# Bidirectional Mamba with sequence-routed experts, then windowed attention with token-routed experts

A Trainium2 kernel in raw Bass, and a series of changes to it. Each change is traced through the code, then its result is given.

The Mamba scan of the first layer runs in 8 steps of 512 tokens, 4 per direction, with 16 states each, so the state index N goes from 0 to 127. For each state the tensor engine spreads a B row and a C row over the partitions in PSUM, the scalar engine copies B to `b_sb` and computes `decay`, the GPSIMD engine forms `drive`, and the vector engine scans and multiplies by C. The tensor engine then accumulates `hc` in the Y banks, `gate_y` multiplies the sum by `z_s` into `yg`, and `finish` projects it through the shared side bank. `ORDER` fixes the tensor engine's sequence, and `READERS` fixes the sequence of the other engines, with each side event moved behind its state. All ordering between engines comes from waits on counted semaphores, with rings of two to four slots between producer and consumer.

## The inputs

The reference program's inputs, by name, type and shape:

~~~text
L0_attn_x: float32 [8, 256, 128]
L0_attn_norm_g: float32 [128]
L0_attn_norm_b: float32 [128]
L0_attn_f_Win: float32 [512, 128]
L0_attn_f_convw: float32 [256, 1, 4]
L0_attn_f_convb: float32 [256]
L0_attn_f_Wx: float32 [40, 256]
L0_attn_f_Wdt: float32 [256, 8]
L0_attn_f_bdt: float32 [256]
L0_attn_f_Alog: float32 [256, 16]
L0_attn_f_D: float32 [256]
L0_attn_f_Wout: float32 [128, 256]
L0_attn_b_Win: float32 [512, 128]
L0_attn_b_convw: float32 [256, 1, 4]
L0_attn_b_convb: float32 [256]
L0_attn_b_Wx: float32 [40, 256]
L0_attn_b_Wdt: float32 [256, 8]
L0_attn_b_bdt: float32 [256]
L0_attn_b_Alog: float32 [256, 16]
L0_attn_b_D: float32 [256]
L0_attn_b_Wout: float32 [128, 256]
L0_ffn_W1: float32 [8, 128, 512]
L0_ffn_b1: float32 [8, 512]
L0_ffn_W2: float32 [8, 512, 128]
L0_ffn_b2: float32 [8, 128]
L0_ffn_Wr: float32 [128, 8]
L0_ffn_br: float32 [8]
L0_ffn_gamma: float32 [128]
L0_ffn_beta: float32 [128]
L1_attn_norm1_w: float32 [128]
L1_attn_norm2_w: float32 [128]
L1_attn_g_wq: float32 [128, 128]
L1_attn_g_kv_down: float32 [128, 32]
L1_attn_g_k_up: float32 [32, 32]
L1_attn_g_v_up: float32 [32, 32]
L1_attn_g_wo: float32 [128, 128]
L1_attn_l_wq: float32 [128, 128]
L1_attn_l_wk: float32 [128, 32]
L1_attn_l_wv: float32 [128, 32]
L1_attn_l_wo: float32 [128, 128]
L1_ffn_Wg: float32 [128, 8]
L1_ffn_W1: float32 [8, 128, 512]
L1_ffn_W2: float32 [8, 512, 128]
~~~

## The kernel

This version passes the check below. Parts that the changes do not touch are left out, as marked.

~~~python
from contextlib import ExitStack
import concourse.bass as bass
from concourse import mybir
from concourse.bass import ds
F32 = mybir.dt.float32
BF16 = mybir.dt.bfloat16
F16 = mybir.dt.float16
U32 = mybir.dt.uint32
ALU = mybir.AluOpType
ACT = mybir.ActivationFunctionType
AX = mybir.AxisListType
P = 128
D = 128
SEQS, SEQ = 8, 256
TOK = SEQS * SEQ
TILES = TOK // P
INNER = 256
HALVES = INNER // P
STATES = 16
RANK = 8
TAPS = 4
LN_EPS = 1e-5
RMS_EPS = 1e-6
EXPERTS = 8
HIDDEN = 512
CHUNKS = HIDDEN // P
HEADS, KV, HD = 16, 4, 8
GROUP = HEADS // KV
LAT = 32
WINDOW = 32
VW = 32
CAP = SEQ // EXPERTS
COLS = 512
PAIRS = TOK // COLS
STEPS = 2 * PAIRS
ALL = STEPS * STATES
UNITS = 2 * HALVES
DEEP = 3
C_BANKS = 4
PAIRS0 = 2 * SEQS
GROUPS = 2 * SEQS // 2
GT = TILES // 4
QH, KH = GT * HEADS, GT * KV
RING = 4
NPAR = TAPS + 3 + STATES
XROWS = 3 * 2 * STATES + RANK
DT_ROW = 3 * 2 * STATES
PACK = HIDDEN + CHUNKS + HIDDEN
PACK1 = 2 * HIDDEN
R_BASE = 1
MASKED = -30000.0
SIGNALS = [
# ... lines 53 to 72 left out
def timeline():
    def events(words):
        names = [word.rstrip("0123456789") for word in words.split()]
        return [(name, *(int(c) for c in word[len(name):])) for name, word in zip(names, words.split())]
# ... lines 77 to 82 left out
    for p in range(PAIRS0):
        if p + 1 < PAIRS0:
            order.append(("up", p + 1))
        order += events(tensor.get(p, "")) + [("down", p)]
        readers += [("down", p)] + events(others.get(p, ""))
    start = len(order)
    for g in range(STEPS):
        slots = {}
        if g:
            slots[4] = ("finish", g - 1)
        if g + 1 < STEPS:
            slots.update({0: ("u", g + 1, 0), 2: ("u", g + 1, 1), 5: ("z", g + 1, 0), 6: ("z", g + 1, 1), 8: ("x", g + 1),
                          9: ("mid", g + 1), 10: ("dt", g + 1, 0), 12: ("dt", g + 1, 1)})
        for j in range(STATES):
            order.append(("spread", g * STATES + j))
            if j in slots:
                order.append(slots[j])
            order.append(("state", g * STATES + j))
    order.append(("end",))
    order.append(("finish", STEPS - 1))
    rest = [ev for ev in order[start:] if ev[0] != "spread"]
    k = 0
    while k + 1 < len(rest):
        if rest[k][0] != "state" and rest[k + 1][0] == "state":
            rest[k], rest[k + 1] = rest[k + 1], rest[k]
            k += 1
        k += 1
    return order, readers + rest
ORDER, READERS = timeline()
STAGE = {kind: {ev: n for n, ev in enumerate(ev for ev in (ORDER if kind == "T" else READERS) if ev[0] == kind)}
         for kind in "ASBCT"}
SIDE = {ev: n for n, ev in enumerate(ev for ev in ORDER if ev[0] in ("gate", "u", "z", "x", "dt", "finish"))}
def attention_timeline():
    slots = {}
    def put(at, *ev):
        slots.setdefault(at, []).append(ev)
# ... lines 119 to 139 left out
BLOCKS = ((0, 0), (1, 1), (0, 1))
UNITS1 = 2 * SEQS * len(BLOCKS) * KV // 2
AT_ORDER, AT_READERS = attention_timeline()
FILL = AT_READERS[:AT_READERS.index(("unit", 0))]
assert set(FILL) == set(AT_ORDER[:len(FILL)])
AT_ORDER, AT_READERS = AT_ORDER[len(FILL):], AT_READERS[len(FILL):]
FILL_AT = {e: FILL[2 * (e - 1):2 * e if e < EXPERTS - 1 else None] for e in range(1, EXPERTS)}
TURN = {ev: n for n, ev in enumerate(ev for ev in FILL + AT_ORDER if ev[0] in ("turn", "back"))}
PREP = {ev: n for n, ev in enumerate(ev for ev in FILL + AT_ORDER if ev[0] in ("T", "L", "Q", "K", "O1", "O2"))}
def build(nc, a, out):
    with ExitStack() as ctx:
        def sb(name, shape, dt=F32):
            return ctx.enter_context(nc.sbuf_tensor(name, shape, dt))
        sem = {name: ctx.enter_context(nc.semaphore(name)) for name in SIGNALS}
        ps = ctx.enter_context(nc.psum_tensor("ps", [P, 8, 512], F32))
# ... lines 155 to 168 left out
        spread_w = sb("spread", [96, 2 * STATES], BF16)
        spreadf = sb("spreadf", [96, 2 * STATES])
        negA = sb("negA", [P, 2, HALVES, STATES])
        l0 = ExitStack()
        def sb(name, shape, dt=F32):
            return l0.enter_context(nc.sbuf_tensor(name, shape, dt))
        w_in = sb("w_in", [P, 2, 2 * INNER])
        w_x = sb("w_x", [P, 2, HALVES, XROWS])
        w_dt = sb("w_dt", [P, 2, INNER])
        u_raw = sb("u_raw", [P, HALVES, COLS])
        conv = sb("conv", [P, HALVES, COLS])
        w_out = sb("w_out", [P, 2, HALVES, D])
        u_s = sb("u_s", [P, 2, HALVES, COLS])
        z_s = sb("z_s", [P, 2, HALVES, COLS])
        dt = sb("dt", [P, 2, HALVES, COLS])
        dtu = sb("dtu", [P, 2, HALVES, COLS])
        dt_a = sb("dt_a", [P, COLS])
        dt_b = sb("dt_b", [P, COLS])
        dtr = sb("dtr", [P, COLS])
        bc = sb("bc", [96, 2, COLS], BF16)
        bc_rest = sb("bc_rest", [96, COLS])
        bc_mid = sb("bc_mid", [96, COLS], BF16)
        b_sb = sb("b_sb", [P, DEEP, COLS])
        w_r = sb("w_r", [P, EXPERTS])
        br = sb("br", [SEQS, EXPERTS])
        b2 = sb("b2", [EXPERTS, D])
        gb = sb("gb", [P, 2, D])
        small = sb("small", [SEQS, 16, EXPERTS])
        iota8 = sb("iota8", [SEQS, EXPERTS])
        pooled = sb("pooled", [P, SEQS])
        index = sb("index", [SEQS, EXPERTS], U32)
        ones8 = sb("ones8", [SEQS, P])
        cwT = sb("cwT", [EXPERTS, SEQS])
        wdiag = sb("wdiag", [SEQS, SEQS, 2])
        cw = sb("cw", [P, 2 * SEQS])
        seqstat = sb("seqstat", [P, 2, 4, 2])
        e0 = ExitStack()
        wbuf = e0.enter_context(nc.sbuf_tensor("wbuf", [P, RING, PACK], F32))
        hT = e0.enter_context(nc.sbuf_tensor("hT", [P, 2, CHUNKS, SEQ], F32))
        e0.close()
        drive = sb("drive", [P, DEEP * HALVES, COLS])
        decay = sb("decay", [P, DEEP * HALVES, COLS])
        h = sb("h", [P, UNITS, COLS])
        hc = sb("hc", [P, DEEP * HALVES, COLS])
        yg = sb("yg", [P, HALVES, COLS])
        l0.close()
        def sb(name, shape, dt=F32):
            return ctx.enter_context(nc.sbuf_tensor(name, shape, dt))
        rope = sb("rope", [P, 2, 2, 2 * D])
        rope_k = sb("rope_k", [P, 2, 2, GT * KV * HD])
# ... lines 219 to 237 left out
        v_ring = sb("v_ring", [P, 2, GT, KV, VW])
        avT = sb("avT", [P, 2, COLS])
        den = sb("den", [P, 2, HEADS])
        latT = sb("latT", [LAT, TOK])
        route = sb("route", [P, 6, TILES, EXPERTS])
        rstat = sb("rstat", [P, 4, TILES])
        mask16 = sb("mask16", [P, TILES, EXPERTS], F16)
        slot = sb("slot", [P, TILES, EXPERTS, CAP])
        slotT = sb("slotT", [P, 2, TILES, P])
        xe = sb("xe", [P, SEQS, EXPERTS, CAP])
        eo = slot[:].rearrange("p t e c -> p (t e c)")[:, 0:SEQS * 2 * D].rearrange("p (b s d) -> p b s d", b=SEQS, s=2)
        probs = sb("probs", [P, 3, KV, COLS])
        wbuf1 = sb("wbuf1", [P, RING, PACK1])
        hT1 = probs[:].rearrange("p n g c -> p (n g c)")[:, 0:2 * CHUNKS * SEQ].rearrange("p (r c n) -> p r c n", r=2, c=CHUNKS)
        heads = moe
        B_BANK, C_BANK, Y_BANK, SIDE_BANK = 0, 1, 5, 7
        PREP_BANK, TURN_BANK, AV_BANK = 6, 7, 4
        BACK_BANK = TURN_BANK
        side = ps[:, SIDE_BANK, :]
        block = ctx.enter_context(nc.Block())
        def after(eng, name, count):
            if not (isinstance(count, int) and count <= 0):
                eng.wait_ge(sem[name], count)
        def seqs(t):
            return t.rearrange("p (b t) -> p b t", t=SEQ)
        @block.sync
        def _(sp):
            for k in range(4):
                rows = slice(4 * k, 4 * k + 4)
                sp.dma_start(x_sb[:, rows], a["x"].rearrange("(t p) d -> p t d", p=P)[:, rows]) \
                    .then_inc(sem[f"x_loaded{k}"], 16)
            sp.dma_start(ident[:], a["ident"]).then_inc(sem["consts_loaded"], 16)
            sp.dma_start(cols[:], a["cols"]).then_inc(sem["consts_loaded"], 16)
            sp.dma_start(par[:], a["par"]).then_inc(sem["consts_loaded"], 16)
# ... lines 272 to 282 left out
            for p in range(PAIRS0):
                after(sp, "e0_down", p - RING + 1)
                e = sp.value_load(index[p // 2:p // 2 + 1, p % 2:p % 2 + 1], min_val=0, max_val=EXPERTS - 1)
                sp.dma_start(wbuf[:, p % RING], a["pack0"][ds(e, 1)].rearrange("e p n -> p (e n)")) \
                    .then_inc(sem[f"expert_loaded{p % RING}"], 16)
            sp.wait_ge(sem["side_free"], SIDE["dt", STEPS - 1, 1] + 1)
            for dst, name in ((rope, "rope"), (rope_k, "rope_k"), (masks, "masks"), (ident16, "ident16"), (w_q, "w_q"), (w_kvd, "w_kvd"),
                              (w_kvu, "w_kvu"), (w_kv, "w_kv"), (w_o, "w_o"), (w_g, "w_g"), (tri, "tri")):
# ... lines 291 to 302 left out
        def _(pool):
            pool.memset(halfc[:], -0.5).then_inc(sem["halfconst"], 1)
            pool.memset(ones8[:], 1.0).then_inc(sem["halfconst"], 1)
            pool.wait_ge(sem["halfconst"], 2)
            def rstd(use):
                after(pool, "var_done", use + 1)
                pool.tensor_tensor(stat[:, 3], stat[:, 2], halfc[:], ALU.pow).then_inc(sem["pow_done"], 1)
            def drive_state(N):
                for half in range(HALVES):
                    after(pool, "b_copied", N + 1)
                    after(pool, "scan_done", 2 * (N - DEEP) + half + 1)
                    pool.tensor_tensor(drive[:, 2 * (N % DEEP) + half], dtu[:, N // STATES % 2, half], b_sb[:, N % DEEP], ALU.mult) \
                        .then_inc(sem["drive_ready"], 1)
            for ev in READERS:
                if ev[0] == "B":
                    rows = slice(4 * ev[2], 4 * ev[2] + 4)
                    pool.wait_ge(sem["ln_var"], STAGE["B"][ev] + 1)
                    pool.tensor_tensor(stat[:, 3, rows], stat[:, 2, rows], halfc[:, rows], ALU.pow).then_inc(sem["ln_pow"], 1)
                elif ev[0] == "state":
                    N = ev[1]
                    if N == 0:
                        pool.wait_ge(sem["dtu_ready"], HALVES)
                        drive_state(0)
                        drive_state(1)
                    if N + 2 < ALL:
                        if (N + 2) % STATES == 0:
                            pool.wait_ge(sem["dtu_ready"], HALVES * ((N + 2) // STATES + 1))
                        drive_state(N + 2)
                elif ev[0] == "dt":
                    _, g, half = ev
                    n = HALVES * g + half
                    pool.wait_ge(sem["dt_ready"], n + 1)
                    pool.wait_ge(sem["u_ready"], g + 1)
                    after(pool, "drive_ready", STATES * HALVES * (g - 1))
                    pool.tensor_tensor(dtu[:, g % 2, half], dt[:, g % 2, half], u_s[:, g % 2, half], ALU.mult) \
                        .then_inc(sem["dtu_ready"], 1)
                elif ev[0] == "down" and ev[1] % 2:
                    b = ev[1] // 2
                    pool.wait_ge(sem["ln0_var"], b + 1)
                    pool.tensor_tensor(seqstat[:, b % 2, 3], seqstat[:, b % 2, 2], halfc[:, 0:2], ALU.pow) \
                        .then_inc(sem["ln0_pow"], 1)
            rstd(0)
            pool.wait_ge(sem["normed"], 1)
            pool.memset(v_ring[:], 0.0).then_inc(sem["ones_ready"], 1)
            pool.wait_ge(sem["ones_ready"], 1)
            pool.memset(v_ring[:, :, :, :, HD:HD + 1], 1.0).then_inc(sem["ones_ready"], 1)
            for ev in FILL + AT_READERS:
                if ev[0] == "rms":
                    rows = slice(GT * (ev[1] % 4), GT * (ev[1] % 4 + 1))
                    pool.wait_ge(sem["rms_var"], ev[1] + 1)
                    pool.tensor_tensor(stat[:, 3, rows], stat[:, 2, rows], halfc[:, rows], ALU.pow).then_inc(sem["rms_pow"], 1)
        @block.scalar
        def _(act):
            act.preload_act_table_set("natural_log_exp_and_others")
            def norm_part(ev):
# ... lines 358 to 362 left out
                elif kind == "T":
                    act.wait_ge(sem["ln_turned"], STAGE["T"][ev] + 1)
                    if use == 0:
                        act.activation(xnT[:, toks], ps[:, k], ACT.Copy).then_inc(sem["ln_copied"], 1)
                    else:
                        act.activation(xmT[:, toks], ps[:, 6], ACT.Identity,
                                       scale=cols[:, 0:1], bias=cols[:, 1:2]).then_inc(sem["ln_copied"], 1)
            def gelu(p):
                after(act, "e0_down", p - 1)
                for c in range(CHUNKS):
                    act.wait_ge(sem["e0_up"], 2 * p + c // 2 + 1)
                    act.activation(hT[:, p % 2, c], ps[:, 2 * (p % 2) + c // 2, (c % 2) * SEQ:(c % 2 + 1) * SEQ], ACT.Gelu,
                                   bias=wbuf[:, p % RING, HIDDEN + c:HIDDEN + c + 1]).then_inc(sem["e0_gelu"], 1)
            def side_part(ev):
# ... lines 377 to 379 left out
                if kind == "u":
                    after(act, "conv_tap", 3 * (HALVES * (g - 1) + half + 1))
                    after(act, "u_ready", g)
                    act.activation(u_raw[:, half], side, ACT.Copy).then_inc(sem["u_copied"], 1)
                    act.activation(conv[:, half], side, ACT.Identity, scale=par[:, dr, half, TAPS - 1:TAPS],
                                   bias=par[:, dr, half, TAPS:TAPS + 1]).then_inc(sem["side_free"], 1)
                elif kind == "z" and half == 0:
                    after(act, "gated", HALVES * (g - 1))
                    act.activation(z_s[:, g % 2, 0], side, ACT.Copy).then_inc(sem["side_free"], 1)
                elif kind == "z":
                    act.activation(z_s[:, g % 2, 1], side, ACT.Silu).then_inc(sem["side_free"], 1)
                    act.wait_ge(sem["side_free"], SIDE["z", g, 0] + 1)
                    act.activation(z_s[:, g % 2, 0], z_s[:, g % 2, 0], ACT.Silu).then_inc(sem["z_ready"], 1)
                    act.wait_ge(sem["conv_tap"], 3 * HALVES * (g + 1))
                    act.activation(u_s[:, g % 2], conv[:], ACT.Silu).then_inc(sem["u_ready"], 1)
                    if g:
                        act.preload_act_table_set("natural_log_exp_and_others")
                elif kind == "x":
                    act.activation(dtr[DT_ROW:DT_ROW + RANK], ps[DT_ROW:DT_ROW + RANK, SIDE_BANK], ACT.Copy) \
                        .then_inc(sem["dtr_ready"], 1)
                    after(act, "c_spread", STATES * (g - 1))
                    act.activation(bc[:, g % 2], ps[0:96, SIDE_BANK], ACT.Copy).then_inc(sem["hi_ready"], 1)
                else:
                    n = HALVES * g + half
# ... lines 404 to 410 left out
                    act.activation(dt_a[:], dt_a[:], ACT.Exp, scale=-1.0).then_inc(sem["dt_exp"], 1)
                    act.wait_ge(sem["dt_exp"], n + 1)
                    act.activation(dt_a[:], dt_a[:], ACT.Ln, bias=1.0).then_inc(sem["dt_ln"], 1)
            def mid(g):
                act.wait_ge(sem["side_free"], SIDE["x", g] + 1)
                after(act, "bc_ready", g)
                act.activation(bc_mid[:], bc_rest[:], ACT.Copy).then_inc(sem["mid_ready"], 1)
            def copy_b(N):
                after(act, "b_spread", N + 1)
                after(act, "drive_ready", 2 * (N - DEEP) + 2)
                act.activation(b_sb[:, N % DEEP], ps[:, B_BANK], ACT.Copy).then_inc(sem["b_copied"], 1)
            def state(N):
                g, j = N // STATES, N % STATES
                lo = 0 if g >= PAIRS else 1
                if j == 0:
                    act.wait_ge(sem["dt_ready"], HALVES * (g + 1))
                    act.wait_ge(sem["a_ready"], 1)
                if N == 0:
                    act.wait_ge(sem["ln0_added"], SEQS)
                    copy_b(0)
                    copy_b(1)
                for half in range(HALVES):
                    turned = N - PAIRS * STATES
                    if N == 0:
                        act.wait_ge(sem["zero_cols"], 1)
                    elif 0 <= turned < DEEP:
                        act.wait_ge(sem["zero_cols"], 2 + 2 * turned + half)
                    after(act, "scan_done", 2 * (N - DEEP) + half + 1)
                    act.activation(seqs(decay[:, 2 * (N % DEEP) + half])[:, :, lo:lo + SEQ - 1],
                                   seqs(dt[:, g % 2, half])[:, :, lo:lo + SEQ - 1],
                                   ACT.Exp, scale=negA[:, g // PAIRS, half, j:j + 1]).then_inc(sem["decay_ready"], 1)
                    if half == 0 and N + 2 < ALL:
                        copy_b(N + 2)
            def gate():
                act.wait_ge(sem["gate_step"], 2)
                act.activation(small[:, 2], small[:, 1], ACT.Exp).then_inc(sem["gate_act"], 1)
                act.wait_ge(sem["gate_step"], 6)
                act.activation(small[:, 9, 0:1], small[:, 8, 0:1], ACT.Exp).then_inc(sem["gate_act"], 1)
            for ev in READERS:
                if ev[0] == "state":
                    state(ev[1])
                elif ev[0] in ("u", "z", "x", "dt"):
                    side_part(ev)
                elif ev[0] in "ASBCT":
                    norm_part(ev)
                elif ev[0] == "mid":
                    mid(ev[1])
                elif ev == ("gate", 0):
                    gate()
# ... lines 460 to 468 left out
            for k in range(4):
                act.wait_ge(sem["turned"], k + 1)
                act.activation(xnT[:, k * 512:(k + 1) * 512], ps[:, k], ACT.Copy).then_inc(sem["turned_copied"], 1)
            act.wait_ge(sem["r_dve"], R_BASE + 2)
            act.activation(route[:, 1], route[:, 0], ACT.Exp).then_inc(sem["r_act"], 1)
# ... lines 474 to 477 left out
            def prepare(ev):
# ... lines 479 to 492 left out
                elif kind == "L":
                    act.wait_ge(sem["prep_ready"], PREP[ev] + 1)
                    act.activation(latT[:, cols_k], ps[0:LAT, PREP_BANK], ACT.Copy).then_inc(sem["prep_free"], 1)
                elif kind == "K":
                    act.wait_ge(sem["prep_ready"], PREP[ev] + 1)
                    act.wait_ge(sem["ones_ready"], 2)
                    after(act, "av_done", 2 * len(BLOCKS) * (G - 1))
                    act.activation(v_ring[:, r, :, :, 0:HD],
                                   ps[:, PREP_BANK, 0:GT * 2 * KV * HD].rearrange("p (t c) -> p t c", t=GT)[:, :, KV * HD:]
                                   .rearrange("p t (g d) -> p t g d", d=HD), ACT.Copy).then_inc(sem["v_ready"], 1)
                elif kind == "sqr":
                    act.wait_ge(sem["roped"], G + 1)
# ... lines 505 to 512 left out
                elif kind == "split":
                    act.wait_ge(sem["qk_normed"], G + 1)
                    if G >= 2:
                        act.wait_ge(sem["turn_q"], TURN["turn", 2 * G - 3, 2] + 1)
                    act.activation(qs[:, r, :, 0:2], qk[:, r, 0:QH].unsqueeze(2).broadcast_to([P, QH, 2, HD]), ACT.Copy) \
                        .then_inc(sem["qk_hi"], 1)
                    act.activation(ks[:, r, :, 0::2], qk[:, r, QH:].unsqueeze(2).broadcast_to([P, KH, 2, HD]), ACT.Copy) \
                        .then_inc(sem["qk_hi"], 1)
                elif kind == "O1":
                    act.wait_ge(sem["prep_ready"], PREP[ev] + 1)
                    act.activation(xmT[:, cols_k], ps[:, PREP_BANK], ACT.Copy).then_inc(sem["prep_free"], 1)
            for e in range(EXPERTS):
                for c in range(CHUNKS):
# ... lines 526 to 550 left out
            def copy_av(n):
                act.wait_ge(sem["av_done"], 3 * (n // 2) + (3 if n % 2 else 1))
                if n >= 2:
                    act.wait_ge(sem["turn_q"], TURN["back", n - 2] + 1)
                act.activation(avT[:, n % 2], ps[:, AV_BANK + n % 2], ACT.Copy).then_inc(sem["av_copied"], 1)
            for ev in AT_READERS:
                if ev[0] == "unit":
# ... lines 558 to 563 left out
        def _(dve):
            def setup():
                dve.wait_ge(sem["consts_loaded"], 48)
                dve.tensor_tensor(spreadf[:], ident[0:96, 0:32], ident[0:96, 32:64], ALU.add).then_inc(sem["spread_ready"], 1)
                dve.wait_ge(sem["spread_ready"], 1)
                dve.tensor_tensor(spread_w[:], spreadf[:], ident[0:96, 64:96], ALU.add).then_inc(sem["spread_ready"], 1)
                for dr in range(2):
                    for half in range(HALVES):
                        dve.tensor_scalar(diagD[:, dr, half], ident[:], par[:, dr, half, TAPS + 2:TAPS + 3], None,
                                          ALU.mult).then_inc(sem["diag_ready"], 1)
                dve.wait_ge(sem["a_exp"], 1)
                dve.tensor_scalar(negA[:], negA[:], -1.0, None, ALU.mult).then_inc(sem["a_ready"], 1)
            def bcast(t):
                return t.unsqueeze(2).broadcast_to([P, TILES, D])
# ... lines 578 to 597 left out
                def over(t):
                    return t.unsqueeze(2).broadcast_to([P, 4, D])
# ... lines 600 to 624 left out
            def side_part(ev):
# ... lines 626 to 641 left out
                elif kind == "x":
                    dve.wait_ge(sem["hi_ready"], g + 1)
                    dve.tensor_tensor(bc_rest[:], ps[0:96, SIDE_BANK], bc[:, g % 2], ALU.subtract) \
                        .then_inc(sem["side_free"], 1)
                elif kind == "mid":
                    dve.wait_ge(sem["mid_ready"], g + 1)
                    dve.tensor_copy(bc[32:64, g % 2], bc_mid[32:64]).then_inc(sem["bc_part"], 1)
                    dve.tensor_tensor(bc[64:96, g % 2], bc_rest[64:96], bc_mid[64:96], ALU.subtract) \
                        .then_inc(sem["bc_ready"], 1)
                elif kind == "dt":
                    dve.wait_ge(sem["dt_ln"], HALVES * g + half + 1)
                    after(dve, "decay_ready", STATES * HALVES * (g - 1))
                    dve.tensor_tensor(dt[:, g % 2, half], dt_a[:], dt_b[:], ALU.add).then_inc(sem["dt_ready"], 1)
            def scan(N, half):
                q = 2 * N + half
                k = 2 * (N % 2) + half
                dve.wait_ge(sem["decay_ready"], q + 1)
                dve.wait_ge(sem["drive_ready"], q + 1)
                after(dve, "hc_ready", q - UNITS + 1)
                turn = slice(None, None, -1) if N // STATES >= PAIRS else slice(None)
                dve.tensor_tensor_scan(h[:, k, turn], decay[:, 2 * (N % DEEP) + half, turn], drive[:, 2 * (N % DEEP) + half, turn], 0.0,
                                       ALU.mult, ALU.add).then_inc(sem["scan_done"], 1)
            def times_c(N, half):
                q = 2 * N + half
                k = 2 * (N % 2) + half
                dve.wait_ge(sem["scan_done"], q + 1)
                dve.wait_ge(sem["c_spread"], N + 1)
                after(dve, "y_added", q - DEEP * HALVES + 1)
                dve.tensor_tensor(hc[:, 2 * (N % DEEP) + half], h[:, k], ps[:, C_BANK + N % C_BANKS], ALU.mult).then_inc(sem["hc_ready"], 1)
            def zero_boundary(slots, col):
                dve.memset(decay[:, slots].rearrange("p k (b t) -> p k b t", t=SEQ)[:, :, :, col:col + 1], 0.0) \
                    .then_inc(sem["zero_cols"], 1)
            def state(N):
                if N == 0:
                    zero_boundary(slice(0, DEEP * HALVES), 0)
                    dve.wait_ge(sem["zero_cols"], 1)
                last = PAIRS * STATES - DEEP <= N < PAIRS * STATES
                scan(N, 0)
                if N:
                    times_c(N - 1, 1)
                if N > STATES and N % STATES == 2:
                    gate_y(N // STATES - 1)
                scan(N, 1)
                for half in range(HALVES):
                    if last:
                        dve.wait_ge(sem["scan_done"], 2 * N + half + 1)
                        zero_boundary(slice(2 * (N % DEEP) + half, 2 * (N % DEEP) + half + 1), SEQ - 1)
                times_c(N, 0)
            def gate_y(g):
                for half in range(HALVES):
                    dve.wait_ge(sem["y_added"], STATES * HALVES * (g + 1) - 1 + half)
                    if g:
                        dve.wait_ge(sem["side_ready"], SIDE["finish", g - 1] + 1)
                    dve.tensor_tensor(yg[:, half], ps[:, Y_BANK + half], z_s[:, g % 2, half], ALU.mult) \
                        .then_inc(sem["gated"], 1)
            def finish(ev):
                g = ev[1]
                rows = slice(4 * (g % PAIRS), 4 * (g % PAIRS) + 4)
                dve.wait_ge(sem["side_ready"], SIDE[ev] + 1)
                if g >= PAIRS:
                    dve.wait_ge(sem["side_free"], SIDE["finish", g - PAIRS] + 1)
                else:
                    dve.wait_ge(sem["ln0_added"], SEQS)
                dve.tensor_tensor((x_sb if g >= PAIRS else acc)[:, rows], acc[:, rows],
                                  side.rearrange("p (t d) -> p t d", d=D), ALU.add).then_inc(sem["side_free"], 1)
            def gate():
                step = [0]
                def link(ins):
                    step[0] += 1
                    ins.then_inc(sem["gate_step"], 1)
                    dve.wait_ge(sem["gate_step"], step[0])
                s = small
                dve.wait_ge(sem["gate_weights_loaded"], 96)
                dve.wait_ge(sem["side_ready"], SIDE["gate", 0] + 1)
                dve.scalar_tensor_tensor(out=s[:, 0], in0=side[0:SEQS, 0:EXPERTS], scalar=1.0 / SEQ, in1=br[:],
                                         op0=ALU.mult, op1=ALU.add).then_inc(sem["side_free"], 1)
                dve.wait_ge(sem["side_free"], SIDE["gate", 0] + 1)
                link(dve.tensor_reduce(s[:, 3, 0:1], s[:, 0], AX.X, ALU.max))
                link(dve.tensor_scalar(s[:, 1], s[:, 0], s[:, 3, 0:1], None, ALU.subtract))
                dve.wait_ge(sem["gate_act"], 1)
                link(dve.tensor_reduce(s[:, 3, 1:2], s[:, 2], AX.X, ALU.add))
                link(dve.reciprocal(s[:, 3, 2:3], s[:, 3, 1:2]))
                link(dve.tensor_scalar(s[:, 4], s[:, 2], s[:, 3, 2:3], None, ALU.mult))
                dve.max(s[:, 5], s[:, 4]).then_inc(sem["cw_ready"], 1)
                dve.wait_ge(sem["cw_ready"], 1)
                link(dve.tensor_tensor(s[:, 8, 0:1], s[:, 5, 1:2], s[:, 5, 0:1], ALU.subtract))
                dve.max_index(index[:], s[:, 5], s[:, 4]).then_inc(sem["index_ready"], 1)
                dve.wait_ge(sem["index_ready"], 1)
                link(dve.tensor_copy(s[:, 6], index[:]))
                dve.wait_ge(sem["gate_act"], 2)
                link(dve.tensor_scalar(s[:, 10, 0:1], s[:, 9, 0:1], 1.0, None, ALU.add))
                link(dve.reciprocal(s[:, 11, 0:1], s[:, 10, 0:1]))
                link(dve.tensor_tensor(s[:, 11, 1:2], s[:, 11, 0:1], s[:, 9, 0:1], ALU.mult))
                for k in range(2):
                    link(dve.tensor_scalar(s[:, 12 + k], iota8[:], s[:, 6, k:k + 1], s[:, 11, k:k + 1],
                                           ALU.is_equal, ALU.mult))
                link(dve.tensor_tensor(s[:, 14], s[:, 12], s[:, 13], ALU.add))
                link(dve.tensor_tensor(wdiag[:], ident[0:SEQS, 0:SEQS].unsqueeze(2).broadcast_to([SEQS, SEQS, 2]),
                                       s[:, 11, 0:2].unsqueeze(1).broadcast_to([SEQS, SEQS, 2]), ALU.mult))
                assert step[0] == 14
            def gate_copy(k):
                dve.wait_ge(sem["side_ready"], SIDE["gate", k] + 1)
                if k == 1:
                    dve.tensor_copy(cwT[:], side[0:EXPERTS, 0:SEQS]).then_inc(sem["side_free"], 1)
                else:
                    dve.tensor_copy(cw[:], side[:, 0:2 * SEQS]).then_inc(sem["side_free"], 1)
# ... lines 748 to 774 left out
                def over(t):
                    return t.unsqueeze(2).broadcast_to([P, 2, D])
                def link(k, ins):
                    ins.then_inc(sem["ln0_step"], 1)
                    dve.wait_ge(sem["ln0_step"], 8 * b + k)
# ... lines 780 to 791 left out
            for ev in READERS:
# ... lines 793 to 811 left out
                elif ev[0] == "setup":
                    setup()
            dve.wait_ge(sem["side_free"], SIDE["finish", STEPS - 1] + 1)
            layernorm(0, x_sb[:], xn[:])
            step = [R_BASE]
            def link(ins):
                step[0] += 1
                ins.then_inc(sem["r_dve"], 1)
                dve.wait_ge(sem["r_dve"], step[0])
            def per_expert(t):
                return t.unsqueeze(2).broadcast_to([P, TILES, EXPERTS])
# ... lines 823 to 913 left out
            def copy_turned(b, part):
                dve.wait_ge(sem["turn_q"], TURN["turn", b, part] + 1)
                if part == 0:
                    after(dve, "scores_ready", 6 * (b - 1))
                    ins = dve.tensor_copy(kT[:, b % 2], ps[:, TURN_BANK, 0:SEQ])
                else:
                    ins = dve.tensor_copy(qT[:, b % 2, :, (part - 1) * P:part * P],
                                          ps[:, TURN_BANK].rearrange("p (j n) -> p j n", n=P))
                ins.then_inc(sem["turn_copied"], 1)
            def fill(e):
                for ev in FILL_AT.get(e, ()):
                    if ev[0] == "turn":
                        copy_turned(ev[1], ev[2])
                    else:
                        prepare(ev)
# ... lines 929 to 960 left out
        def _(pe):
            def side_free(ev):
                after(pe, "side_free", SIDE[ev])
            pe.wait_ge(sem["consts_loaded"], 48)
            def norm_part(ev):
                _, use, k = ev
                pe.wait_ge(sem["ln_done"], STAGE["C"]["C", use, k] + 1)
                if use and k:
                    pe.wait_ge(sem["ln_copied"], STAGE["T"]["T", 1, k - 1] + 1)
                bank = 6 if use else k
                for t in range(4):
                    last = pe.transpose(ps[:, bank, t * P:(t + 1) * P], (xm if use else xn)[:, 4 * k + t], ident[:])
                last.then_inc(sem["ln_turned"], 1)
            def project(ev):
                kind, g, half = (*ev, 0)[:3]
                dr = g // PAIRS
                toks = slice((g % PAIRS) * COLS, (g % PAIRS + 1) * COLS)
                side_free(ev)
                if kind in "uz":
                    c = (kind == "z") * INNER + half * P
                    pe.wait_ge(sem["mamba_weights_loaded"], 64)
                    pe.wait_ge(sem["ln_copied"], STAGE["T"]["T", 1, g % PAIRS] + 1)
                    last = pe.matmul(side, w_in[:, dr, c:c + P], xmT[:, toks], start=True, stop=True)
                elif kind == "x":
                    pe.wait_ge(sem["u_ready"], g + 1)
                    for h2 in range(HALVES):
                        last = pe.matmul(ps[0:XROWS, SIDE_BANK], w_x[:, dr, h2], u_s[:, g % 2, h2],
                                         start=(h2 == 0), stop=(h2 == HALVES - 1))
                else:
                    pe.wait_ge(sem["dtr_ready"], g + 1)
                    last = pe.matmul(side, w_dt[DT_ROW:DT_ROW + RANK, dr, half * P:(half + 1) * P],
                                     dtr[DT_ROW:DT_ROW + RANK], start=True, stop=True)
                last.then_inc(sem["side_ready"], 1)
            def add_y(N):
                g = N // STATES
                if N % STATES == 0:
                    after(pe, "gated", HALVES * g)
                    for half in range(HALVES):
                        pe.matmul(ps[:, Y_BANK + half], diagD[:, g // PAIRS, half], u_s[:, g % 2, half],
                                  start=True, stop=True, skip_group_check=True)
                for half in range(HALVES):
                    pe.wait_ge(sem["hc_ready"], 2 * N + half + 1)
                    pe.matmul(ps[:, Y_BANK + half], ident[:], hc[:, 2 * (N % DEEP) + half], start=False, stop=True,
                              skip_group_check=True).then_inc(sem["y_added"], 1)
            def spread_b(N):
                g, j = N // STATES, N % STATES
                if j == 0:
                    pe.wait_ge(sem["bc_ready"], g + 1)
                after(pe, "b_copied", N)
                pe.matmul(ps[:, B_BANK], spread_w[:, j:j + 1].broadcast_to([96, P]), bc[:, g % 2],
                          start=True, stop=True).then_inc(sem["b_spread"], 1)
            def spread(N):
                g, j = N // STATES, N % STATES
                if N == 0:
                    pe.wait_ge(sem["spread_ready"], 2)
                    pe.wait_ge(sem["diag_ready"], 4)
                    pe.wait_ge(sem["e0_added"], PAIRS0)
                    spread_b(0)
                    spread_b(1)
                if N + 2 < ALL:
                    spread_b(N + 2)
                after(pe, "hc_ready", 2 * (N - C_BANKS) + 2)
                pe.matmul(ps[:, C_BANK + N % C_BANKS], spread_w[:, STATES + j:STATES + j + 1].broadcast_to([96, P]),
                          bc[:, g % 2], start=True, stop=True).then_inc(sem["c_spread"], 1)
            def finish(ev):
                g = ev[1]
                side_free(ev)
                pe.wait_ge(sem["gated"], HALVES * (g + 1))
                for t in range(4):
                    for half in range(HALVES):
                        last = pe.matmul(side[:, t * D:(t + 1) * D], yg[:, half, t * P:(t + 1) * P],
                                         w_out[:, g // PAIRS, half], start=(half == 0), stop=(half == HALVES - 1))
                last.then_inc(sem["side_ready"], 1)
            def gate(ev):
                side_free(ev)
                if ev[1] == 0:
                    pe.wait_ge(sem["pool_mean"], 4)
                    pe.wait_ge(sem["gate_weights_loaded"], 96)
                    last = pe.matmul(side[0:SEQS, 0:EXPERTS], pooled[:], w_r[:], start=True, stop=True)
                elif ev[1] == 1:
                    pe.wait_ge(sem["gate_step"], 14)
                    last = pe.transpose(side[0:EXPERTS, 0:SEQS], small[:, 14], ident[0:SEQS, 0:SEQS])
                else:
                    pe.wait_ge(sem["halfconst"], 2)
                    last = pe.matmul(side[:, 0:2 * SEQS], ones8[:], wdiag[:].rearrange("p b k -> p (b k)"),
                                     start=True, stop=True)
                last.then_inc(sem["side_ready"], 1)
            def up(p):
                r, k = p % RING, p % 2
                x = xnT[:, p // 2 * SEQ:(p // 2 + 1) * SEQ]
                pe.wait_ge(sem[f"expert_loaded{r}"], 16 * (p // RING + 1))
                after(pe, "e0_gelu", CHUNKS * (p - 1))
                for c in range(CHUNKS):
                    last = pe.matmul(ps[:, 2 * k + c // 2, (c % 2) * SEQ:(c % 2 + 1) * SEQ],
                                     wbuf[:, r, c * P:(c + 1) * P], x, start=True, stop=True)
                    if c % 2:
                        last.then_inc(sem["e0_up"], 1)
# ... lines 1058 to 1071 left out
            def bias():
                pe.wait_ge(sem["side_free"], SIDE["gate", 2] + 1)
                for b in range(SEQS):
                    last = pe.matmul(ps[:, 4 + b // 4, (b % 4) * D:(b % 4 + 1) * D], cwT[:, b:b + 1].broadcast_to([EXPERTS, P]),
                                     b2[:], start=True, stop=True)
                last.then_inc(sem["bias_ready"], 1)
# ... lines 1078 to 1114 left out
            pe.matmul(ps[:, 5, 64:128], tri[:, 1], mask16[:, 0::2], start=True, stop=False)
            pe.matmul(ps[:, 5, 64:128], tri[:, 0], mask16[:, 1::2], start=False, stop=True).then_inc(sem["r_pe"], 1)
            pe.wait_ge(sem["r_dve"], R_BASE + 13)
            for k in range(4):
# ... lines 1119 to 1130 left out
            def prepare(ev):
# ... lines 1132 to 1153 left out
                last.then_inc(sem["prep_ready"], 1)
            def turn(b, part):
                G, r = b // 2, b // 2 % 2
                first = 2 * (b % 2)
# ... lines 1158 to 1171 left out
            def up(e):
                pe.wait_ge(sem[f"expert_loaded{e % RING}"], 16 * (PAIRS0 // RING + e // RING + 1))
                after(pe, "e_gelu", CHUNKS * (e - 1))
                for c in range(CHUNKS):
                    last = pe.matmul(ps[:, 2 * (e % 2) + c // 2, (c % 2) * SEQ:(c % 2 + 1) * SEQ],
                                     wbuf1[:, e % RING, c * P:(c + 1) * P], xe[:, :, e],
                                     start=True, stop=True)
                    if c % 2:
                        last.then_inc(sem["e_up"], 1)
            def down(e):
                pe.wait_ge(sem["e_gelu"], CHUNKS * (e + 1))
                after(pe, "e_out", e - 1)
                for c in range(CHUNKS):
                    last = pe.matmul(ps[:, 4 + e % 2, 0:SEQ], wbuf1[:, e % RING, HIDDEN + c * D:HIDDEN + (c + 1) * D],
                                     hT1[:, e % 2, c], start=(c == 0), stop=(c == CHUNKS - 1))
                last.then_inc(sem["e_down"], 1)
# ... lines 1188 to 1212 left out
            def scores(U):
# ... lines 1214 to 1218 left out
                if t % 3 < 2:
                    pe.wait_ge(sem["turn_copied"], TURN["turn", b, 1 + t % 3] + 1)
                after(pe, "probs_ready", U - 1)
                near = slice(P - WINDOW, P)
# ... lines 1223 to 1256 left out
            def turn_back(n):
                pe.wait_ge(sem["av_copied"], n + 1)
                after(pe, "turn_copied", TURN["back", n])
                for j in range(GROUP):
                    last = pe.transpose(ps[:, BACK_BANK, j * P:(j + 1) * P], avT[:, n % 2, j * P:(j + 1) * P], ident[:])
                last.then_inc(sem["turn_q"], 1)
# ... lines 1263 to 1275 left out
    def mamba(p):
        w = {k: np.asarray(v[f"L0_attn_{p}_{k}"]) for k in ("Win", "convw", "convb", "Wx", "Wdt", "bdt", "Alog", "D", "Wout")}
        per = np.concatenate([w["convw"][:, 0], w["convb"][:, None], w["bdt"][:, None], w["D"][:, None], w["Alog"]], 1)
        bc = w["Wx"][RANK:].T
        return {
            "par": per.reshape(HALVES, P, NPAR).transpose(1, 0, 2),
            "w_in": w["Win"].T,
            "w_x": np.concatenate([bc, bc, bc, w["Wx"][:RANK].T], 1).reshape(HALVES, P, XROWS).transpose(1, 0, 2),
            "w_dt": w["Wdt"].T,
            "w_out": w["Wout"].T.reshape(HALVES, P, D).transpose(1, 0, 2),
        }
# ... lines 1287 to 1309 left out
def constants():
# ... lines 1311 to 1315 left out
    for base in (1000000.0, 10000.0):
# ... lines 1317 to 1320 left out
        ropes.append([np.tile(t, (1, HEADS)).reshape(2, P, D).transpose(1, 0, 2).reshape(P, 2 * D) for t in (cos, sin)])
# ... lines 1322 to 1333 left out
def kernel(**inputs):
# ... lines 1335 to 1340 left out
    for name, a in layouts(inputs).items():
        a = _np.ascontiguousarray(a)
        arrays[f"in_{name}"] = a
        args[name] = nc.dram_tensor(f"in_{name}", a.shape, _mybir.dt.from_np(a.dtype), kind="ExternalInput").ap()
    out = nc.dram_tensor("out", (TOK, D), F32, kind="ExternalOutput").ap()
# ... lines 1346 to 1349 left out
~~~

## The check

Each version is built for the chip and then run in the instruction-level simulator with its race detector on. The run must end, and the outputs must be finite and agree with the reference within bounds. A version can fail by a data race (a PSUM bank conflict among them), a semaphore race, a deadlock, NaN or inf, wrong values, a read of memory that it has not written, or a refusal by the build. The simulator fills memory that was never written with NaN and refuses most reads of bytes that still belong to an earlier tile.

## Change 1, to the kernel above

~~~diff
--- before.py
+++ after.py
@@ -36,7 +36,7 @@
 ALL = STEPS * STATES
 UNITS = 2 * HALVES
 DEEP = 3
-C_BANKS = 4
+C_BANKS = 2
 PAIRS0 = 2 * SEQS
 GROUPS = 2 * SEQS // 2
 GT = TILES // 4
@@ -250,7 +250,7 @@
         wbuf1 = sb("wbuf1", [P, RING, PACK1])
         hT1 = probs[:].rearrange("p n g c -> p (n g c)")[:, 0:2 * CHUNKS * SEQ].rearrange("p (r c n) -> p r c n", r=2, c=CHUNKS)
         heads = moe
-        B_BANK, C_BANK, Y_BANK, SIDE_BANK = 0, 1, 5, 7
+        B_BANK, C_BANK, Y_BANK, SIDE_BANK = 0, 1, 3, 7
         PREP_BANK, TURN_BANK, AV_BANK = 6, 7, 4
         BACK_BANK = TURN_BANK
         side = ps[:, SIDE_BANK, :]
@@ -679,7 +679,7 @@
                 scan(N, 0)
                 if N:
                     times_c(N - 1, 1)
-                if N > STATES and N % STATES == 2:
+                if N > STATES and N % STATES == 3:
                     gate_y(N // STATES - 1)
                 scan(N, 1)
                 for half in range(HALVES):
@@ -692,7 +692,7 @@
                     dve.wait_ge(sem["y_added"], STATES * HALVES * (g + 1) - 1 + half)
                     if g:
                         dve.wait_ge(sem["side_ready"], SIDE["finish", g - 1] + 1)
-                    dve.tensor_tensor(yg[:, half], ps[:, Y_BANK + half], z_s[:, g % 2, half], ALU.mult) \
+                    dve.tensor_tensor(yg[:, half], ps[:, Y_BANK + 2 * (g % 2) + half], z_s[:, g % 2, half], ALU.mult) \
                         .then_inc(sem["gated"], 1)
             def finish(ev):
                 g = ev[1]
@@ -1000,7 +1000,7 @@
                                   start=True, stop=True, skip_group_check=True)
                 for half in range(HALVES):
                     pe.wait_ge(sem["hc_ready"], 2 * N + half + 1)
-                    pe.matmul(ps[:, Y_BANK + half], ident[:], hc[:, 2 * (N % DEEP) + half], start=False, stop=True,
+                    pe.matmul(ps[:, Y_BANK + 2 * (g % 2) + half], ident[:], hc[:, 2 * (N % DEEP) + half], start=False, stop=True,
                               skip_group_check=True).then_inc(sem["y_added"], 1)
             def spread_b(N):
                 g, j = N // STATES, N % STATES
~~~

The change cuts the C ring to two PSUM banks, picks the Y banks by step parity in gate_y and the accumulating matmuls, and moves gate_y one state later. Two things are to be checked: whether the diagD matmul in add_y opens the banks that the step's accumulation and gate_y use, and whether gate_y is reachable while add_y waits on gated for HALVES * g.

C takes banks 1 and 2, and Y owns banks 3 to 6. `gate_y` and the `ident` matmuls index `Y_BANK + 2 * (g % 2) + half`: banks 3 and 4 at even g, 5 and 6 at odd g. The opening matmul still reads `pe.matmul(ps[:, Y_BANK + half], diagD[:, g // PAIRS, half], u_s[:, g % 2, half],`, so its `start=True` always falls on 3 and 4.

In step 1 the diagD product lands in 3 and 4 while the 16 `start=False` matmuls per half go to 5 and 6. The Trainium skill's PSUM page states that such a matmul adds wherever the written bit is set. Step 1 sets the bits of all 512 columns and `add_y` opens only 3 and 4, so step 3 adds onto step 1's sum. Every odd step also lacks its diagD term.

`gate_y(0)` runs in `state(19)`. The last `times_c` ahead of it, (18, 1), asks `y_added` for 37 - 6 + 1 = 32, which `add_y(15)` brings before `add_y(16)` waits on `gated`. The `y_added` waits close no circle, and wrong sums enter `yg` at odd g.

Verdict: it gives wrong values.

Result: the version gave wrong values.

~~~text
output 0 (8, 256, 128): relative error 1.012e+00 (under 2e-2 is asked for); farthest at (7, 64, 114): 573.1644897460938 for -13.137458801269531
~~~

## Change 2, to the kernel above

~~~diff
--- before.py
+++ after.py
@@ -36,7 +36,7 @@
 ALL = STEPS * STATES
 UNITS = 2 * HALVES
 DEEP = 3
-C_BANKS = 4
+C_BANKS = 2
 PAIRS0 = 2 * SEQS
 GROUPS = 2 * SEQS // 2
 GT = TILES // 4
@@ -89,10 +89,10 @@
     for g in range(STEPS):
         slots = {}
         if g:
-            slots[4] = ("finish", g - 1)
+            slots[5] = ("finish", g - 1)
         if g + 1 < STEPS:
-            slots.update({0: ("u", g + 1, 0), 2: ("u", g + 1, 1), 5: ("z", g + 1, 0), 6: ("z", g + 1, 1), 8: ("x", g + 1),
-                          9: ("mid", g + 1), 10: ("dt", g + 1, 0), 12: ("dt", g + 1, 1)})
+            slots.update({0: ("u", g + 1, 0), 1: ("u", g + 1, 1), 3: ("z", g + 1, 0), 4: ("z", g + 1, 1), 7: ("x", g + 1),
+                          8: ("mid", g + 1), 9: ("dt", g + 1, 0), 11: ("dt", g + 1, 1)})
         for j in range(STATES):
             order.append(("spread", g * STATES + j))
             if j in slots:
@@ -250,7 +250,7 @@
         wbuf1 = sb("wbuf1", [P, RING, PACK1])
         hT1 = probs[:].rearrange("p n g c -> p (n g c)")[:, 0:2 * CHUNKS * SEQ].rearrange("p (r c n) -> p r c n", r=2, c=CHUNKS)
         heads = moe
-        B_BANK, C_BANK, Y_BANK, SIDE_BANK = 0, 1, 5, 7
+        B_BANK, C_BANK, Y_BANK, SIDE_BANK = 0, 1, 3, 7
         PREP_BANK, TURN_BANK, AV_BANK = 6, 7, 4
         BACK_BANK = TURN_BANK
         side = ps[:, SIDE_BANK, :]
@@ -679,7 +679,7 @@
                 scan(N, 0)
                 if N:
                     times_c(N - 1, 1)
-                if N > STATES and N % STATES == 2:
+                if N > STATES and N % STATES == 3:
                     gate_y(N // STATES - 1)
                 scan(N, 1)
                 for half in range(HALVES):
@@ -692,7 +692,7 @@
                     dve.wait_ge(sem["y_added"], STATES * HALVES * (g + 1) - 1 + half)
                     if g:
                         dve.wait_ge(sem["side_ready"], SIDE["finish", g - 1] + 1)
-                    dve.tensor_tensor(yg[:, half], ps[:, Y_BANK + half], z_s[:, g % 2, half], ALU.mult) \
+                    dve.tensor_tensor(yg[:, half], ps[:, Y_BANK + 2 * (g % 2) + half], z_s[:, g % 2, half], ALU.mult) \
                         .then_inc(sem["gated"], 1)
             def finish(ev):
                 g = ev[1]
@@ -994,13 +994,13 @@
             def add_y(N):
                 g = N // STATES
                 if N % STATES == 0:
-                    after(pe, "gated", HALVES * g)
+                    after(pe, "gated", HALVES * (g - 1))
                     for half in range(HALVES):
-                        pe.matmul(ps[:, Y_BANK + half], diagD[:, g // PAIRS, half], u_s[:, g % 2, half],
+                        pe.matmul(ps[:, Y_BANK + 2 * (g % 2) + half], diagD[:, g // PAIRS, half], u_s[:, g % 2, half],
                                   start=True, stop=True, skip_group_check=True)
                 for half in range(HALVES):
                     pe.wait_ge(sem["hc_ready"], 2 * N + half + 1)
-                    pe.matmul(ps[:, Y_BANK + half], ident[:], hc[:, 2 * (N % DEEP) + half], start=False, stop=True,
+                    pe.matmul(ps[:, Y_BANK + 2 * (g % 2) + half], ident[:], hc[:, 2 * (N % DEEP) + half], start=False, stop=True,
                               skip_group_check=True).then_inc(sem["y_added"], 1)
             def spread_b(N):
                 g, j = N // STATES, N % STATES
~~~

The change cuts the C ring to two PSUM banks, gives Y two bank pairs by step parity, relaxes add_y's gated wait, and shifts the side slots and gate_y. Two things are to be checked: whether gated at HALVES * (g - 1) means gate_y has read the pair that diagD reopens, and whether the new slot order leaves no wait cycle through side_free, gated and hc_ready.

Step g uses banks 3 and 4 or 5 and 6 by parity, so its pair was last used by step g-2. `gate_y` increments `gated` once per half, on the multiply that reads the bank. A count of 2(g-1) therefore covers `gate_y(0)` to `gate_y(g-2)`, and diagD reopens a pair already read; step g-1's pair is the other one.

`gate_y(g-1)` runs in `state(16g+3)`, after `times_c(16g+2, 1)`. It needs `spread(16g+2)` and `y_added` 32g from `add_y(16g-1)`. `spread(N)` waits `hc_ready` for 2N-2, so through N = 16g+4 it needs only products issued before `gate_y`.

The first tensor entry that depends on `gate_y(g-1)` is z(g+1, 1) at slot 4: its `side_free` count includes z(g+1, 0), whose scalar copy, issued after `decay` of state 16g+3, waits `gated` for 2g. The kernel above has `finish` at slot 4 behind that same count, so `add_y(16g-1)` is issued ahead of slot 4, and the diff moves no `add_y` call. `finish` at slot 5 asks for the same count, and the `gated` wait of `add_y(16g)` only for `gate_y(g-2)`. No circle forms.

Verdict: it passes the check.

Result: the version passed the check.

## Change 3, on top of change 2

This one passes the check and is taken as given; later changes start from it.

~~~diff
--- before.py
+++ after.py
@@ -36,6 +36,9 @@
 ALL = STEPS * STATES
 UNITS = 2 * HALVES
 DEEP = 3
+DRIVES = 3
+B_RING = 4
+AHEAD = 3
 C_BANKS = 2
 PAIRS0 = 2 * SEQS
 GROUPS = 2 * SEQS // 2
@@ -89,10 +92,10 @@
     for g in range(STEPS):
         slots = {}
         if g:
-            slots[5] = ("finish", g - 1)
+            slots[7] = ("finish", g - 1)
         if g + 1 < STEPS:
-            slots.update({0: ("u", g + 1, 0), 1: ("u", g + 1, 1), 3: ("z", g + 1, 0), 4: ("z", g + 1, 1), 7: ("x", g + 1),
-                          8: ("mid", g + 1), 9: ("dt", g + 1, 0), 11: ("dt", g + 1, 1)})
+            slots.update({0: ("u", g + 1, 0), 2: ("u", g + 1, 1), 5: ("z", g + 1, 0), 6: ("z", g + 1, 1), 9: ("x", g + 1),
+                          10: ("mid", g + 1), 11: ("dt", g + 1, 0), 13: ("dt", g + 1, 1)})
         for j in range(STATES):
             order.append(("spread", g * STATES + j))
             if j in slots:
@@ -188,7 +191,7 @@
         bc = sb("bc", [96, 2, COLS], BF16)
         bc_rest = sb("bc_rest", [96, COLS])
         bc_mid = sb("bc_mid", [96, COLS], BF16)
-        b_sb = sb("b_sb", [P, DEEP, COLS])
+        b_sb = sb("b_sb", [P, B_RING, COLS])
         w_r = sb("w_r", [P, EXPERTS])
         br = sb("br", [SEQS, EXPERTS])
         b2 = sb("b2", [EXPERTS, D])
@@ -206,7 +209,7 @@
         wbuf = e0.enter_context(nc.sbuf_tensor("wbuf", [P, RING, PACK], F32))
         hT = e0.enter_context(nc.sbuf_tensor("hT", [P, 2, CHUNKS, SEQ], F32))
         e0.close()
-        drive = sb("drive", [P, DEEP * HALVES, COLS])
+        drive = sb("drive", [P, DRIVES * HALVES, COLS])
         decay = sb("decay", [P, DEEP * HALVES, COLS])
         h = sb("h", [P, UNITS, COLS])
         hc = sb("hc", [P, DEEP * HALVES, COLS])
@@ -310,8 +313,8 @@
             def drive_state(N):
                 for half in range(HALVES):
                     after(pool, "b_copied", N + 1)
-                    after(pool, "scan_done", 2 * (N - DEEP) + half + 1)
-                    pool.tensor_tensor(drive[:, 2 * (N % DEEP) + half], dtu[:, N // STATES % 2, half], b_sb[:, N % DEEP], ALU.mult) \
+                    after(pool, "scan_done", 2 * (N - DRIVES) + half + 1)
+                    pool.tensor_tensor(drive[:, 2 * (N % DRIVES) + half], dtu[:, N // STATES % 2, half], b_sb[:, N % B_RING], ALU.mult) \
                         .then_inc(sem["drive_ready"], 1)
             for ev in READERS:
                 if ev[0] == "B":
@@ -322,12 +325,13 @@
                     N = ev[1]
                     if N == 0:
                         pool.wait_ge(sem["dtu_ready"], HALVES)
-                        drive_state(0)
-                        drive_state(1)
-                    if N + 2 < ALL:
-                        if (N + 2) % STATES == 0:
-                            pool.wait_ge(sem["dtu_ready"], HALVES * ((N + 2) // STATES + 1))
-                        drive_state(N + 2)
+                        for first in range(DRIVES - 1):
+                            drive_state(first)
+                    M = N + DRIVES - 1
+                    if M < ALL:
+                        if M % STATES == 0:
+                            pool.wait_ge(sem["dtu_ready"], HALVES * (M // STATES + 1))
+                        drive_state(M)
                 elif ev[0] == "dt":
                     _, g, half = ev
                     n = HALVES * g + half
@@ -417,8 +421,8 @@
                 act.activation(bc_mid[:], bc_rest[:], ACT.Copy).then_inc(sem["mid_ready"], 1)
             def copy_b(N):
                 after(act, "b_spread", N + 1)
-                after(act, "drive_ready", 2 * (N - DEEP) + 2)
-                act.activation(b_sb[:, N % DEEP], ps[:, B_BANK], ACT.Copy).then_inc(sem["b_copied"], 1)
+                after(act, "drive_ready", 2 * (N - B_RING) + 2)
+                act.activation(b_sb[:, N % B_RING], ps[:, B_BANK], ACT.Copy).then_inc(sem["b_copied"], 1)
             def state(N):
                 g, j = N // STATES, N % STATES
                 lo = 0 if g >= PAIRS else 1
@@ -427,8 +431,8 @@
                     act.wait_ge(sem["a_ready"], 1)
                 if N == 0:
                     act.wait_ge(sem["ln0_added"], SEQS)
-                    copy_b(0)
-                    copy_b(1)
+                    for first in range(AHEAD):
+                        copy_b(first)
                 for half in range(HALVES):
                     turned = N - PAIRS * STATES
                     if N == 0:
@@ -439,8 +443,8 @@
                     act.activation(seqs(decay[:, 2 * (N % DEEP) + half])[:, :, lo:lo + SEQ - 1],
                                    seqs(dt[:, g % 2, half])[:, :, lo:lo + SEQ - 1],
                                    ACT.Exp, scale=negA[:, g // PAIRS, half, j:j + 1]).then_inc(sem["decay_ready"], 1)
-                    if half == 0 and N + 2 < ALL:
-                        copy_b(N + 2)
+                    if half == 0 and N + AHEAD < ALL:
+                        copy_b(N + AHEAD)
             def gate():
                 act.wait_ge(sem["gate_step"], 2)
                 act.activation(small[:, 2], small[:, 1], ACT.Exp).then_inc(sem["gate_act"], 1)
@@ -659,7 +663,7 @@
                 dve.wait_ge(sem["drive_ready"], q + 1)
                 after(dve, "hc_ready", q - UNITS + 1)
                 turn = slice(None, None, -1) if N // STATES >= PAIRS else slice(None)
-                dve.tensor_tensor_scan(h[:, k, turn], decay[:, 2 * (N % DEEP) + half, turn], drive[:, 2 * (N % DEEP) + half, turn], 0.0,
+                dve.tensor_tensor_scan(h[:, k, turn], decay[:, 2 * (N % DEEP) + half, turn], drive[:, 2 * (N % DRIVES) + half, turn], 0.0,
                                        ALU.mult, ALU.add).then_inc(sem["scan_done"], 1)
             def times_c(N, half):
                 q = 2 * N + half
@@ -679,7 +683,7 @@
                 scan(N, 0)
                 if N:
                     times_c(N - 1, 1)
-                if N > STATES and N % STATES == 3:
+                if N > STATES and N % STATES == 4:
                     gate_y(N // STATES - 1)
                 scan(N, 1)
                 for half in range(HALVES):
@@ -1015,10 +1019,10 @@
                     pe.wait_ge(sem["spread_ready"], 2)
                     pe.wait_ge(sem["diag_ready"], 4)
                     pe.wait_ge(sem["e0_added"], PAIRS0)
-                    spread_b(0)
-                    spread_b(1)
-                if N + 2 < ALL:
-                    spread_b(N + 2)
+                    for first in range(AHEAD):
+                        spread_b(first)
+                if N + AHEAD < ALL:
+                    spread_b(N + AHEAD)
                 after(pe, "hc_ready", 2 * (N - C_BANKS) + 2)
                 pe.matmul(ps[:, C_BANK + N % C_BANKS], spread_w[:, STATES + j:STATES + j + 1].broadcast_to([96, P]),
                           bc[:, g % 2], start=True, stop=True).then_inc(sem["c_spread"], 1)
~~~

## Change 4, on top of change 3

~~~diff
--- before.py
+++ after.py
@@ -696,7 +696,7 @@
                     dve.wait_ge(sem["y_added"], STATES * HALVES * (g + 1) - 1 + half)
                     if g:
                         dve.wait_ge(sem["side_ready"], SIDE["finish", g - 1] + 1)
-                    dve.tensor_tensor(yg[:, half], ps[:, Y_BANK + 2 * (g % 2) + half], z_s[:, g % 2, half], ALU.mult) \
+                    dve.tensor_tensor(yg[:, half], ps[:, Y_BANK + half], z_s[:, g % 2, half], ALU.mult) \
                         .then_inc(sem["gated"], 1)
             def finish(ev):
                 g = ev[1]
@@ -998,9 +998,9 @@
             def add_y(N):
                 g = N // STATES
                 if N % STATES == 0:
-                    after(pe, "gated", HALVES * (g - 1))
+                    after(pe, "gated", HALVES * g)
                     for half in range(HALVES):
-                        pe.matmul(ps[:, Y_BANK + 2 * (g % 2) + half], diagD[:, g // PAIRS, half], u_s[:, g % 2, half],
+                        pe.matmul(ps[:, Y_BANK + half], diagD[:, g // PAIRS, half], u_s[:, g % 2, half],
                                   start=True, stop=True, skip_group_check=True)
                 for half in range(HALVES):
                     pe.wait_ge(sem["hc_ready"], 2 * N + half + 1)
~~~

The change returns gate_y's read and add_y's diagD matmul to Y_BANK + half and makes add_y wait on gated for HALVES * g. Two things are to be checked: whether the accumulating ident matmuls use the banks that diagD opens and gate_y reads at every step, and whether times_c's y_added waits before gate_y can be met while add_y waits on gated.

`gate_y` and the diagD matmul now use `ps[:, Y_BANK + half]`, while the `ident` matmuls keep `ps[:, Y_BANK + 2 * (g % 2) + half]`. In step 0 all three mean banks 3 and 4. At odd g the accumulation would go to 5 and 6, which nothing in `add_y` opens, and `gate_y` would read only the diagD term. That is a fault, but the first such matmul stands in `add_y(16)`, behind its `gated` wait, so the second place is met first.

`gate_y(0)` is called in `state(20)`. Before it the vector engine must finish `state(19)`, whose last line is `times_c(N, 0)`: q = 38, and `after(dve, "y_added", q - DEEP * HALVES + 1)` asks for 33. `add_y` increments `y_added` twice per state, so states 0 to 15 give 32, and the 33rd comes from the first `ident` matmul of `add_y(16)`.

Ahead of that matmul `after(pe, "gated", HALVES * g)` asks for 2. `gated` stays at 0 until `gate_y(0)` runs. The tensor engine waits for `gate_y(0)`, the vector engine waits in front of it for `y_added` 33, and neither can move.

Verdict: it deadlocks.

Result: the version deadlocked.

~~~text
DeadlockException: Deadlock detected!
simulate(): machine quiescent with 38 timeline(s) still parked — deadlock:
  core 0 I-1650: parked on SemWait { wait: SyncWait { sync_type: semaphore, id: 153, ant_name: Some("b_spread"), wait_mode: sem_ge_imm, wait_value: Some(24), wait_reg: None }, receive_overhead_ns: 4 }
  core 0 I-307: parked on SemWait { wait: SyncWait { sync_type: semaphore, id: 137, ant_name: Some("side_free"), wait_mode: sem_ge_imm, wait_value: Some(65), wait_reg: None }, receive_overhead_ns: 0 }
  core 0 I-4070: parked on SemWait { wait: SyncWait { sync_type: semaphore, id: 160, ant_name: Some("y_added"), wait_mode: sem_ge_imm, wait_value: Some(33), wait_reg: None }, receive_overhead_ns: 7 }
[cut]
~~~

## Change 5, on top of change 3

~~~diff
--- before.py
+++ after.py
@@ -431,8 +431,8 @@
                     act.wait_ge(sem["a_ready"], 1)
                 if N == 0:
                     act.wait_ge(sem["ln0_added"], SEQS)
-                    for first in range(AHEAD):
-                        copy_b(first)
+                    copy_b(0)
+                    copy_b(1)
                 for half in range(HALVES):
                     turned = N - PAIRS * STATES
                     if N == 0:
@@ -443,8 +443,8 @@
                     act.activation(seqs(decay[:, 2 * (N % DEEP) + half])[:, :, lo:lo + SEQ - 1],
                                    seqs(dt[:, g % 2, half])[:, :, lo:lo + SEQ - 1],
                                    ACT.Exp, scale=negA[:, g // PAIRS, half, j:j + 1]).then_inc(sem["decay_ready"], 1)
-                    if half == 0 and N + AHEAD < ALL:
-                        copy_b(N + AHEAD)
+                    if half == 0 and N + 2 < ALL:
+                        copy_b(N + 2)
             def gate():
                 act.wait_ge(sem["gate_step"], 2)
                 act.activation(small[:, 2], small[:, 1], ACT.Exp).then_inc(sem["gate_act"], 1)
~~~

The change makes the scalar engine copy B two states ahead through copy_b, while spread_b on the tensor engine still runs AHEAD, three, states ahead. Two things are to be checked: whether each b_copied wait in spread_b can be met without work that the tensor engine issues after it, and whether every copy_b(N) reads B_BANK while it holds the spread of state N.

`spread(N)` issues `spread_b(N+3)`, which waits `b_copied` for N+3, that is `copy_b(N+2)`. The scalar engine issues that copy in `state(N)`, after the first decay, which waits for the scan of state N-3, at a step's start for `dt_ready`, fed by the dt entries at slots 11 and 13 before it, and in states 64 to 66 for `zero_cols`, which the vector engine raises after the scans of states 61 to 63. The copy waits `b_spread` for N+3, from `spread_b(N+2)` in `spread(N-1)`, and `drive_ready` for 2N-2, `drive_state(N-2)`.

Side events ahead of the scalar engine's `state(N)` belong to earlier slots, which `ORDER` puts before `spread(N)`. One of them, z(g+1, 0), waits for `gate_y(g-1)` and so holds back `spread(16g+6)`; in the version it starts from, `spread(16g+5)` already waits `hc_ready` for 32g+8, the product just before `gate_y(g-1)`, which asks `y_added` for 32g+2, so the `add_y` calls this needs precede `spread(16g+5)`. At the start `spread_b(2)` needs `copy_b(1)`, and `spread_b(3)` needs `copy_b(2)`, issued in `state(0)`. No wait depends on later tensor work.

`spread_b(N)` waits `b_copied` for N and `copy_b(N)` waits `b_spread` for N+1, so spread and copy alternate strictly on the one bank: `spread_b(N+1)` cannot overwrite it before `copy_b(N)` has read it. Both sides cover N = 0 to 127 once, the copies as 0, 1 and then N+2.

Verdict: it passes the check.

Result: the version passed the check.

## Change 6, on top of change 3

~~~diff
--- before.py
+++ after.py
@@ -38,7 +38,7 @@
 DEEP = 3
 DRIVES = 3
 B_RING = 4
-AHEAD = 3
+AHEAD = 2
 C_BANKS = 2
 PAIRS0 = 2 * SEQS
 GROUPS = 2 * SEQS // 2
@@ -663,7 +663,7 @@
                 dve.wait_ge(sem["drive_ready"], q + 1)
                 after(dve, "hc_ready", q - UNITS + 1)
                 turn = slice(None, None, -1) if N // STATES >= PAIRS else slice(None)
-                dve.tensor_tensor_scan(h[:, k, turn], decay[:, 2 * (N % DEEP) + half, turn], drive[:, 2 * (N % DRIVES) + half, turn], 0.0,
+                dve.tensor_tensor_scan(h[:, k, turn], decay[:, 2 * (N % DEEP) + half, turn], drive[:, 2 * (N % DEEP) + half, turn], 0.0,
                                        ALU.mult, ALU.add).then_inc(sem["scan_done"], 1)
             def times_c(N, half):
                 q = 2 * N + half
@@ -683,7 +683,7 @@
                 scan(N, 0)
                 if N:
                     times_c(N - 1, 1)
-                if N > STATES and N % STATES == 4:
+                if N > STATES and N % STATES == 2:
                     gate_y(N // STATES - 1)
                 scan(N, 1)
                 for half in range(HALVES):
~~~

The change sets AHEAD to two, indexes drive in scan by DEEP, and calls gate_y at the third state of a step. Two things are to be checked: whether the y_added count that gate_y awaits can be reached without anything the vector engine does later, and whether scan reads the drive slot that drive_state filled for the same N and half.

`gate_y(g-1)` now runs in `state(16g+2)`, after `times_c(16g+1, 1)`. It waits `y_added` for 32g, the second increment of `add_y(16g-1)`, whose `hc_ready` 32g comes from `times_c(16g-1, 1)` in `state(16g)`. By `gate_y` the vector engine has issued `hc_ready` up to 32g+4. `spread(N)` asks for 2N-2, so every spread through 16g+3 passes without later vector work.

The side entries up to there are u(g+1, 0) and u(g+1, 1) at slots 0 and 2, and the second waits for a release by the scalar engine. The kernel above has `finish(g-1)`, which waits `gated` for 2g, at slot 4, so `add_y(16g-1)` must be issued before that entry and, as `spread` calls no `add_y`, ahead of `spread(16g+4)`. The diff moves no `add_y` call, so the count is reached.

`spread_b` and `copy_b` both take their lead from `AHEAD`, so they stay in step. `DRIVES` and `DEEP` are both 3. `drive_state` writes `2 * (N % DRIVES) + half` and `scan` reads `2 * (N % DEEP) + half`, the same slot. `scan` waits `drive_ready` for 2N+half+1, that very write, and the next write to the slot waits `scan_done` for this scan.

Verdict: it passes the check.

Result: the version passed the check.
